# Layer-normed cross-attention with masked softmax, output projection and residual

A Trainium2 kernel in raw Bass, and a series of changes to it. Each change is traced through the code, then its result is given.

The kernel normalises and transposes `x`, projects it to queries for 8 head groups, and then runs 16 attention steps, one per group and batch, before the output projection and the residual add. In the projections and the scores, float32 operands are split into a high and a low float32r part, so that three products stand for one. In a step the tensor queue works through 8 key tiles: scores go to `SX`, the scalar queue writes their exponentials to the four-slot ring `PR`, and `values` accumulates in `PV`. Denominators gather in `SM`, partly from sums that Pool forms in `acc`; the vector queue takes row maxima from `MX` and reciprocals of `SM`, and Pool's `normalise` scales `QA`. The five queues are ordered only by semaphores that count upwards, some of them started with a few increments so that first uses of a buffer pass.

## The inputs

The reference program's inputs, by name, type and shape:

~~~text
x: float32 [2, 512, 1024]
ctx_4096: float32 [2, 1024, 1024]
mask_BxS2_bf1: bool [2, 1024]
L0_xattn_Wq: float32 [1024, 1024]
L0_xattn_Wout: float32 [1024, 1024]
L0_xattn_ln_gamma: float32 [1024]
L0_xattn_ln_beta: float32 [1024]
~~~

## The kernel

This version passes the check below.

~~~python
import numpy as np
import concourse.bass as bass
from concourse import mybir
F32 = mybir.dt.float32
F32R = mybir.dt.float32r
BF16 = mybir.dt.bfloat16
U8 = mybir.dt.uint8
ALU = mybir.AluOpType
ACT = mybir.ActivationFunctionType
BATCH, S, HID = 2, 512, 1024
T = 1024
HD = 32
P = 128
HPG = P // HD
GROUPS = HID // P
STEPS = GROUPS * BATCH
TOK = BATCH * S
TOK_TILES = TOK // P
KCH = HID // P
TT = T // P
ST = S // P
RING = 4
BIAS = 3 * HD
ROWS = BIAS + 2
SCALE = float(HD) ** -0.5
EPS = 1e-5
BIG = 3.0e38
POOL_TILES = (0, 1, 3, 4, 6)
ADDS = len(POOL_TILES) - 1
SUM_SLOT = 1
M_ITEMS = HPG * ST
EARLY = M_ITEMS // 2
def step_items(last2, last1):
    order = [("keys", 2, 0)] + [("max", 1, i) for i in range(EARLY, M_ITEMS)]
    order += [("max", 2, i) for i in range(3)]
    slots = [order[2 * s:2 * s + 2] for s in range(6)]
    slots.append([("bias", 1, 0), ("max", 2, 3), ("max", 2, 4)])
    slots.append([("max", 2, 5), ("max", 2, 6), ("max", 2, 7)])
    gone = {2} if last2 else set()
    gone |= {1, 2} if last1 else set()
    return [[i for i in s if i[1] not in gone] for s in slots]
def items_of(n):
    return step_items(n + 2 >= STEPS, n + 1 >= STEPS)
HEAD, REST = range(0, 3), range(3, TT)
PRO_VECTOR_ITEMS = 2 + M_ITEMS + EARLY
STEP_VECTOR_ITEMS = 1 + M_ITEMS
def build(nc, x, ctx, mask, wq, wout, gamma, beta, out):
    def sb(name, shape, dt):
        return nc.alloc_sbuf_tensor(name, shape, dt)
    ident = sb("ident", [P, P], F32)
    ones = sb("ones", [P, HD], F32)
    QA = sb("QA", [P, STEPS, S], F32)
    R = sb("R", [P, RING * HPG * (T + S)], F32R)
    KSZ, QSZ = HPG * T, HPG * S
    KS = [R[:, r * KSZ:(r + 1) * KSZ].rearrange("p (h t) -> p h t", h=HPG) for r in range(RING)]
    q0 = RING * KSZ
    QS = [R[:, q0 + r * QSZ:q0 + (r + 1) * QSZ].rearrange("p (h s) -> p h s", h=HPG) for r in range(RING)]
    XTh = R[:, 0:KCH * TOK].rearrange("p (k s) -> p k s", k=KCH)
    XTl = R[:, KCH * TOK:2 * KCH * TOK].rearrange("p (k s) -> p k s", k=KCH)
    w0 = 2 * KCH * TOK
    WTh = [R[:, w0 + g * HID:w0 + (g + 1) * HID].rearrange("p (k n) -> p k n", k=KCH) for g in range(2)]
    WTl = [R[:, w0 + (2 + g) * HID:w0 + (3 + g) * HID].rearrange("p (k n) -> p k n", k=KCH) for g in range(2)]
    WOh, WOl = XTh, XTl
    AH, AL = WTh, WTl
    C = [sb(f"C{r}", [P, TT, P], F32) for r in range(RING)]
    YT = [C[3][:, 4 * i:4 * i + 4, :].rearrange("p a c -> p (a c)") for i in range(2)]
    PR = sb("PR", [P, RING, HPG, S], F32)
    XS = PR[:, :, :, :].rearrange("p a b c -> p (a b c)").rearrange("p (t c) -> p t c", t=TOK_TILES)
    acc = sb("acc", [P, HPG, S], F32)
    WS = [acc[:, 2 * g:2 * g + 2, :].rearrange("p a b -> p (a b)") for g in range(2)]
    KTh = sb("KTh", [P, T], F32R)
    KTl = sb("KTl", [P, T], F32R)
    QTh = sb("QTh", [P, S], F32R)
    QTl = sb("QTl", [P, S], F32R)
    rsum = sb("rsum", [P, S], F32)
    BT = sb("BT", [2 * HPG, S], F32R)
    maskadd = sb("maskadd", [P, BATCH, T], BF16)
    maskrow = rsum[:, :].bitcast(U8).rearrange("p (b t) -> p b t", b=BATCH)
    mx = sb("mx", [P, 2, M_ITEMS], F32)
    mxh = sb("mxh", [P, 2, M_ITEMS], F32R)
    MM = sb("MM", [P, (ST - 1) * 2 * HPG + P], F32)
    aux = sb("aux", [P, P], F32)
    auxm = sb("auxm", [P, P], U8)
    cols = sb("cols", [P, P], F32)
    stats = sb("stats", [P, TOK_TILES, 2, 6], F32)
    mv = sb("mv", [P, TOK_TILES, 2], F32)
    veps = sb("veps", [P, TOK_TILES], F32)
    sd = sb("sd", [P, TOK_TILES], F32)
    rstd = sb("rstd", [P, TOK_TILES], F32)
    newt = sb("newt", [P, TOK_TILES], F32)
    nmr = sb("nmr", [P, TOK_TILES], F32)
    GAM, BET, MSK = 0, 32, 64
    MX = [nc.alloc_psum_tensor(f"MX{i}", [P, T], F32) for i in range(2)]
    SX = [nc.alloc_psum_tensor(f"SX{i}", [P, S], F32) for i in range(2)]
    PV = nc.alloc_psum_tensor("PV", [P, S], F32)
    SM = nc.alloc_psum_tensor("SM", [P, S], F32)
    QP = [PV, SM]
    sem = nc.alloc_semaphore
    const_done = sem("const_done")
    aux_in, aux_ready, aux_t, cols_ready = sem("aux_in"), sem("aux_ready"), sem("aux_t"), sem("cols_ready")
    maskrow_in, mask_ready = sem("maskrow_in"), sem("mask_ready")
    onesrow_ready, onesrow_in = sem("onesrow_ready"), sem("onesrow_in")
    x_in = [sem(f"x_in{t}") for t in range(TOK_TILES)]
    chain = sem("chain")
    var_ready, sd_ready, norm_ready, xn_ready = sem("var_ready"), sem("sd_ready"), sem("norm_ready"), sem("xn_ready")
    xt_ready, y_ready, xt_split = sem("xt_ready"), sem("y_ready"), sem("xt_split")
    w_in = [sem(f"w_in{g}") for g in range(2)]
    wt_ready, wt_hi, wt_lo, q_done, q_copied = sem("wt_ready"), sem("wt_hi"), sem("wt_lo"), sem("q_done"), sem("q_copied")
    c_in = [sem(f"c_in{r}") for r in range(RING)]
    kt_ready, kt_hi, kt_lo, qt_hi, qt_lo = sem("kt_ready"), sem("kt_hi"), sem("kt_lo"), sem("qt_hi"), sem("qt_lo")
    stack_in = [sem(f"stack_in{h}") for h in range(HPG)]
    m_ready, mx_freed, mm_ready, bt_ready, bt_done, bias_in = (
        sem("m_ready"), sem("mx_freed"), sem("mm_ready"), sem("bt_ready"), sem("bt_done"), sem("bias_in"))
    scores_ready, exp_done, tile_used, pool_used = sem("scores_ready"), sem("exp_done"), sem("tile_used"), sem("pool_used")
    gate = sem("gate")
    pv_done, pv_copied, sums_done, rsum_done, attn_done = (
        sem("pv_done"), sem("pv_copied"), sem("sums_done"), sem("rsum_done"), sem("attn_done"))
    wo_in = [sem(f"wo_in{g}") for g in range(2)]
    wo_ready, wo_hi, wo_lo = sem("wo_ready"), sem("wo_hi"), sem("wo_lo")
    xr_in = [sem(f"xr_in{q}") for q in range(2)]
    ah_done, al_done, o_ready, o_added = sem("ah_done"), sem("al_done"), sem("o_ready"), sem("o_added")
    out_in = [sem(f"out_in{q}") for q in range(2)]
    ctx_v = ctx.rearrange("b (t p) (g c) -> p b t g c", p=P, c=P)
    xt_v = x.rearrange("b (t p) c -> p (b t) c", p=P)
    out_v = out.rearrange("b (t p) c -> p (b t) c", p=P)
    wq_v = wq.rearrange("(g p) c -> p g c", p=P)
    wo_v = wout.rearrange("(g p) c -> p g c", p=P)
    QAt = QA[:, :, :].rearrange("p (g b) s -> p g (b s)", b=BATCH)
    main_loops = STEPS // RING
    with nc.Block() as block:
        @block.sync
        def _(sp):
            for t in range(4):
                sp.dma_start(XS[:, t, :], xt_v[:, t, :]).then_inc(x_in[t], 16)
            sp.dma_start(WS[0], wq_v[:, 0, :]).then_inc(w_in[0], 16)
            sp.dma_start(WS[1], wq_v[:, 1, :]).then_inc(w_in[1], 16)
            for t in range(4, TOK_TILES):
                sp.dma_start(XS[:, t, :], xt_v[:, t, :]).then_inc(x_in[t], 16)
            for n in range(3):
                sp.dma_start(C[n][:, :, :], ctx_v[:, n % BATCH, :, n // BATCH, :]).then_inc(c_in[n], 16)
            with sp.Fori(0, GROUPS // 2 - 1) as i:
                for g in range(2):
                    sp.wait_ge(wt_ready, 2 * i + g + 1)
                    sp.dma_start(WS[g], wq_v[:, bass.ds(2 * i + g + 2, 1), :].rearrange("p a c -> p (a c)")).then_inc(w_in[g], 16)
            def stack(n, u):
                r = u % RING
                sp.wait_ge(qt_hi, n + 1)
                sp.wait_ge(kt_hi, n + 1)
                sp.wait_ge(kt_lo, n + 1)
                sp.wait_ge(qt_lo, n + 1)
                for h in range(HPG):
                    own = slice(h * HD, (h + 1) * HD)
                    sp.dma_start(KS[r][0:HD, h, :].bitcast(F32), KTh[own, :].bitcast(F32)).then_inc(stack_in[h], 16)
                    sp.dma_start(KS[r][HD:2 * HD, h, :].bitcast(F32), KTl[own, :].bitcast(F32)).then_inc(stack_in[h], 16)
                    sp.dma_start(KS[r][2 * HD:3 * HD, h, :].bitcast(F32), KTh[own, :].bitcast(F32)).then_inc(stack_in[h], 16)
                    sp.dma_start(QS[r][0:HD, h, :].bitcast(F32), QTh[own, :].bitcast(F32)).then_inc(stack_in[h], 16)
                    sp.dma_start(QS[r][HD:2 * HD, h, :].bitcast(F32), QTh[own, :].bitcast(F32)).then_inc(stack_in[h], 16)
                    sp.dma_start(QS[r][2 * HD:3 * HD, h, :].bitcast(F32), QTl[own, :].bitcast(F32)).then_inc(stack_in[h], 16)
            def bias_rows(n, u):
                r = u % RING
                sp.wait_ge(bt_done, n + 1)
                for h in range(HPG):
                    sp.dma_start(QS[r][BIAS:ROWS, h, :].bitcast(F32), BT[2 * h:2 * h + 2, :].bitcast(F32)).then_inc(bias_in, 16)
            sp.wait_ge(q_done, BATCH * GROUPS)
            sp.wait_ge(onesrow_ready, 1)
            for r in range(RING):
                sp.dma_start(KS[r][BIAS:ROWS, :, :].rearrange("p h t -> p (h t)").bitcast(F32),
                             PR[0:2, 0:2, :, :].rearrange("p a b c -> p (a b c)")).then_inc(onesrow_in, 16)
            stack(0, 0)
            stack(1, 1)
            bias_rows(0, 0)
            def step(j, u, last):
                n = RING * j + u
                if not (last and u >= 1):
                    sp.wait_ge(pv_done, n)
                    m = u + 3
                    sp.dma_start(C[m % RING][:, :, :],
                                 ctx_v[:, m % BATCH, :, bass.ds(2 * j + m // BATCH, 1), :].rearrange("p t a c -> p t (a c)")
                                 ).then_inc(c_in[m % RING], 16)
                if not (last and u >= 2):
                    stack(n + 2, u + 2)
                if not (last and u >= 3):
                    bias_rows(n + 1, u + 1)
            with sp.Fori(0, main_loops - 1) as j:
                for u in range(RING):
                    step(j, u, False)
            for u in range(RING):
                step(main_loops - 1, u, True)
            sp.wait_ge(sums_done, STEPS)
            for g in range(2):
                sp.dma_start(WS[g], wo_v[:, g, :]).then_inc(wo_in[g], 16)
            for q in range(2):
                sp.dma_start(XS[:, q, :], xt_v[:, q, :]).then_inc(xr_in[q], 16)
            with sp.Fori(0, GROUPS // 2 - 1) as i:
                for g in range(2):
                    sp.wait_ge(wo_ready, 2 * i + g + 1)
                    sp.dma_start(WS[g], wo_v[:, bass.ds(2 * i + g + 2, 1), :].rearrange("p a c -> p (a c)")).then_inc(wo_in[g], 16)
            def store(t, q):
                sp.wait_ge(o_added, 2 * t + 2)
                sp.dma_start(out_v[:, bass.ds(t, 1), :].rearrange("p a c -> p (a c)"), XS[:, 2 + q, :]).then_inc(out_in[q], 16)
            with sp.Fori(0, TOK_TILES // 2 - 1) as i:
                for q in range(2):
                    t = 2 * i + q
                    store(t, q)
                    sp.dma_start(XS[:, q, :], xt_v[:, bass.ds(t + 2, 1), :].rearrange("p a c -> p (a c)")).then_inc(xr_in[q], 16)
            for q in range(2):
                store(TOK_TILES - 2 + q, q)
            for q in range(2):
                sp.wait_ge(out_in[q], 16 * TOK_TILES // 2)
        @block.gpsimd
        def _(pool):
            nc.gpsimd.memset(ident[:, :], 0.0).then_inc(const_done, 1)
            nc.gpsimd.memset(aux[:, :], 0.0).then_inc(const_done, 1)
            nc.gpsimd.memset(ones[:, :], 1.0).then_inc(const_done, 1)
            pool.wait_ge(const_done, 3)
            nc.gpsimd.affine_select(out=ident[:, :], in_=ident[:, :], compare_op=ALU.not_equal, fill=1.0,
                                    base=0, pattern=[[-1, P]], channel_multiplier=1).then_inc(const_done, 1)
            pool.dma_start(aux[GAM:GAM + KCH, :], gamma.rearrange("(k p) -> k p", p=P)).then_inc(aux_in, 16)
            pool.dma_start(aux[BET:BET + KCH, :], beta.rearrange("(k p) -> k p", p=P)).then_inc(aux_in, 16)
            pool.dma_start(auxm[MSK:MSK + BATCH * TT, :], mask.rearrange("b (t p) -> (b t) p", p=P)).then_inc(aux_in, 16)
            pool.dma_start(maskrow, mask.rearrange("b t -> (b t)").partition_broadcast(P).rearrange("p (b t) -> p b t", b=BATCH)).then_inc(maskrow_in, 16)
            nc.gpsimd.memset(MM[:, :], 0.0).then_inc(const_done, 1)
            pool.wait_ge(xt_ready, BATCH * KCH)
            nc.gpsimd.memset(PR[0:2, 0:2, :, :], 1.0).then_inc(onesrow_ready, 1)
            def query_low(n):
                pool.wait_ge(qt_hi, n + 1)
                pool.sem_inc(gate, 1)
                nc.gpsimd.tensor_tensor(QTl[:, :], QA[:, bass.ds(n, 1), :].rearrange("p a s -> p (a s)"),
                                        QTh[:, :].bitcast(F32), ALU.subtract).then_inc(qt_lo, 1)
            pool.wait_ge(q_copied, 2 + BATCH * GROUPS)
            query_low(0)
            query_low(1)
            pool.sem_inc(pool_used, ADDS)
            def normalise(n):
                pool.wait_ge(pv_copied, n + 1)
                pool.wait_ge(rsum_done, 4 * (n + 1))
                pool.sem_inc(gate, 1)
                at = QA[:, bass.ds(n, 1), :].rearrange("p a s -> p (a s)")
                nc.gpsimd.tensor_tensor(at, at, rsum[:, :], ALU.mult).then_inc(attn_done, 1)
            def add_probs(n, k):
                first, tt = POOL_TILES[0], POOL_TILES[k + 1]
                if k == 0:
                    pool.wait_ge(sums_done, n)
                else:
                    pool.wait_ge(pool_used, ADDS * n + ADDS + k)
                pool.wait_ge(exp_done, 2 + TT * HPG * n + HPG * (tt + 1))
                a = PR[:, first % RING, :, :] if k == 0 else acc[:, :, :]
                nc.gpsimd.tensor_tensor(acc[:, :, :], a, PR[:, tt % RING, :, :], ALU.add).then_inc(pool_used, 1)
            def step(j, u, last):
                n = RING * j + u
                for k in range(1, ADDS):
                    add_probs(n, k)
                if not (last and u >= 1):
                    query_low(n + 3)
                if not (last and u >= 3):
                    add_probs(n + 1, 0)
                normalise(n)
            query_low(2)
            add_probs(0, 0)
            with pool.Fori(0, main_loops - 1) as j:
                for u in range(RING):
                    step(j, u, False)
            for u in range(RING):
                step(main_loops - 1, u, True)
        @block.scalar
        def _(act):
            for b in range(BATCH):
                act.wait_ge(var_ready, b + 1)
                ts = slice(b * ST, (b + 1) * ST)
                nc.scalar.activation(sd[:, ts], veps[:, ts], ACT.Sqrt).then_inc(sd_ready, 1)
                act.wait_ge(norm_ready, b + 1)
                for t in range(b * ST, (b + 1) * ST):
                    nc.scalar.activation(XS[:, t, :], XS[:, t, :], ACT.Identity, scale=rstd[:, t:t + 1],
                                         bias=nmr[:, t:t + 1]).then_inc(xn_ready, 1)
                if b == 0:
                    act.wait_ge(cols_ready, 1)
                for k in range(KCH):
                    i = b * KCH + k
                    act.wait_ge(xt_ready, i + 1)
                    if i >= 2:
                        act.wait_ge(xt_split, i - 1)
                    nc.scalar.activation(YT[i % 2], SX[i % 2][:, :], ACT.Identity, scale=cols[:, GAM + k:GAM + k + 1],
                                         bias=cols[:, BET + k:BET + k + 1]).then_inc(y_ready, 1)
            def wt_high(g, par):
                act.wait_ge(wt_ready, g + 1)
                nc.scalar.activation(WTh[par].rearrange("p k n -> p (k n)"), MX[par][:, :], ACT.Copy).then_inc(wt_hi, 1)
            def q_copy(g):
                for b in range(BATCH):
                    act.wait_ge(q_done, 2 * g + b + 1)
                    nc.scalar.activation(QA[:, bass.ds(BATCH * g + b, 1), :].rearrange("p a s -> p (a s)"),
                                         QP[b][:, :], ACT.Copy).then_inc(q_copied, 1)
            act.sem_inc(q_copied, 2)
            wt_high(0, 0)
            def q_group(g, par, more):
                if more:
                    act.wait_ge(q_done, 2 * g)
                    wt_high(g + 1, 1 - par)
                q_copy(g)
            with act.Fori(0, GROUPS // 2 - 1) as i:
                for par in range(2):
                    q_group(2 * i + par, par, True)
            q_group(GROUPS - 2, 0, True)
            q_group(GROUPS - 1, 1, False)
            def key_high(n, par):
                act.wait_ge(kt_ready, n + 1)
                for h in range(HPG):
                    act.wait_ge(stack_in[h], 96 * n)
                nc.scalar.activation(KTh[:, :], MX[par][:, :], ACT.Copy).then_inc(kt_hi, 1)
            def bias_copy(n, par):
                act.wait_ge(bt_ready, n + 1)
                act.wait_ge(bias_in, 64 * n)
                nc.scalar.activation(BT[:, :], MX[par][0:2 * HPG, 0:S], ACT.Copy).then_inc(bt_done, 1)
            def exps(n, u, tt, pair):
                for h in (2 * pair, 2 * pair + 1):
                    q = TT * HPG * n + HPG * tt + h
                    if h == 0:
                        act.wait_ge(tile_used, TT * n + tt + 1)
                        old, m = (tt - RING, n) if tt >= RING else (tt + RING, n - 1)
                        if old in POOL_TILES:
                            act.wait_ge(pool_used, ADDS * m + ADDS + max(POOL_TILES.index(old), 1))
                    act.wait_ge(scores_ready, q + 1)
                    b = u % BATCH
                    nc.scalar.activation(PR[:, tt % RING, h, :], SX[h % 2][:, :], ACT.Exp, scale=SCALE,
                                         bias=cols[:, MSK + b * TT + tt:MSK + b * TT + tt + 1]).then_inc(exp_done, 1)
            key_high(0, 0)
            key_high(1, 1)
            act.sem_inc(exp_done, 2)
            bias_copy(0, 0)
            def pv_copy(n):
                act.wait_ge(pv_done, n + 1)
                nc.scalar.activation(QA[:, bass.ds(n, 1), :].rearrange("p a s -> p (a s)"), PV[:, :], ACT.Copy).then_inc(pv_copied, 1)
            def slots(n, u, items, which, first=False):
                at = 1 + sum(len(i) for i in items[:which[0]])
                for tt in which:
                    exps(n, u, tt, 0)
                    for kind, a, i in items[tt]:
                        if kind == "keys":
                            key_high(n + a, at % 2)
                        if kind == "bias":
                            bias_copy(n + a, at % 2)
                        at += 1
                    exps(n, u, tt, 1)
                    if tt == 0 and not first:
                        pv_copy(n - 1)
            slots(0, 0, step_items(False, False), HEAD, first=True)
            with act.Fori(0, main_loops - 1) as j:
                for u in range(RING):
                    slots(RING * j + u, u, step_items(False, False), REST)
                    slots(RING * j + u + 1, u + 1, step_items(False, False), HEAD)
            for n in range(STEPS - RING, STEPS):
                slots(n, n % RING, items_of(n), REST)
                if n < STEPS - 1:
                    slots(n + 1, (n + 1) % RING, items_of(n + 1), HEAD)
            pv_copy(STEPS - 1)
            with act.Fori(0, GROUPS // 2) as i:
                for par in range(2):
                    o = 2 * i + par
                    act.wait_ge(wo_ready, o + 1)
                    nc.scalar.activation(WOh[:, :, bass.ds(o * P, P)], MX[par][:, :].rearrange("p (g n) -> p g n", n=P),
                                         ACT.Copy).then_inc(wo_hi, 1)
        @block.vector
        def _(dve):
            links = [0]
            def link(ins):
                links[0] += 1
                ins.then_inc(chain, 1)
                dve.wait_ge(chain, links[0])
            for b in range(BATCH):
                ts = slice(b * ST, (b + 1) * ST)
                for t in range(b * ST, (b + 1) * ST):
                    dve.wait_ge(x_in[t], 16)
                    for half in range(2):
                        ins = nc.vector.bn_stats(stats[:, t, half, :], XS[:, t, half * 512:(half + 1) * 512])
                link(ins)
                for t in range(b * ST, (b + 1) * ST):
                    ins = nc.vector.bn_aggr(mv[:, t, :], stats[:, t, :, :].rearrange("p a b -> p (a b)"))
                link(ins)
                nc.vector.tensor_scalar(veps[:, ts], mv[:, ts, 1], EPS, None, ALU.add).then_inc(var_ready, 1)
                if b == 0:
                    dve.wait_ge(aux_in, 48)
                    dve.wait_ge(const_done, 5)
                    nc.vector.tensor_scalar(aux[MSK:MSK + BATCH * TT, :], auxm[MSK:MSK + BATCH * TT, :], BIG, -BIG,
                                            ALU.mult, ALU.add).then_inc(aux_ready, 1)
                    dve.wait_ge(aux_t, 1)
                    nc.vector.tensor_copy(cols[:, :], MX[1][:, 0:P]).then_inc(cols_ready, 1)
                dve.wait_ge(sd_ready, b + 1)
                link(nc.vector.reciprocal(rstd[:, ts], sd[:, ts]))
                link(nc.vector.tensor_tensor(newt[:, ts], rstd[:, ts], rstd[:, ts], ALU.mult))
                link(nc.vector.tensor_tensor(newt[:, ts], newt[:, ts], veps[:, ts], ALU.mult))
                link(nc.vector.tensor_scalar(newt[:, ts], newt[:, ts], -0.5, 1.5, ALU.mult, ALU.add))
                link(nc.vector.tensor_tensor(rstd[:, ts], rstd[:, ts], newt[:, ts], ALU.mult))
                nc.vector.scalar_tensor_tensor(nmr[:, ts], mv[:, ts, 0], -1.0, rstd[:, ts], ALU.mult, ALU.mult).then_inc(norm_ready, 1)
                for k in range(KCH):
                    i = b * KCH + k
                    dst = slice(b * S, (b + 1) * S)
                    dve.wait_ge(y_ready, i + 1)
                    link(nc.vector.tensor_copy(XTh[:, k, dst], YT[i % 2]))
                    nc.vector.tensor_tensor(XTl[:, k, dst], YT[i % 2], XTh[:, k, dst].bitcast(F32), ALU.subtract).then_inc(xt_split, 1)
            def w_low(g, par):
                dve.wait_ge(wt_hi, g + 1)
                nc.vector.tensor_tensor(WTl[par].rearrange("p k n -> p (k n)"), MX[par][:, :],
                                        WTh[par].rearrange("p k n -> p (k n)").bitcast(F32), ALU.subtract).then_inc(wt_lo, 1)
            w_low(0, 0)
            with dve.Fori(0, GROUPS // 2 - 1) as i:
                for par in range(2):
                    w_low(2 * i + par + 1, 1 - par)
            w_low(GROUPS - 1, 1)
            for b in range(BATCH):
                dve.wait_ge(maskrow_in, 16)
                ins = nc.vector.tensor_scalar(maskadd[:, b, :], maskrow[:, b, :], BIG, -BIG, ALU.mult, ALU.add)
            link(ins)
            def query_high(n):
                for h in range(HPG):
                    dve.wait_ge(stack_in[h], 96 * n)
                nc.vector.tensor_copy(QTh[:, :], QA[:, bass.ds(n, 1), :].rearrange("p a s -> p (a s)")).then_inc(qt_hi, 1)
            def key_low(n, par):
                dve.wait_ge(kt_hi, n + 1)
                nc.vector.tensor_tensor(KTl[:, :], MX[par][:, :], KTh[:, :].bitcast(F32), ALU.subtract).then_inc(kt_lo, 1)
                dve.wait_ge(kt_lo, n + 1)
                dve.sem_inc(mx_freed, 1)
            def maximum(n, u, i, par):
                h, st = divmod(i, ST)
                c = st * HPG + h
                dve.wait_ge(m_ready, M_ITEMS * n + i + 1)
                dve.sem_inc(gate, 1)
                nc.vector.tensor_tensor_reduce(out=MX[par][:, :], in0=MX[par][:, :], in1=maskadd[:, u % BATCH, :], scale=1.0,
                                               scalar=-BIG, op0=ALU.add, op1=ALU.max,
                                               accum_out=mx[:, u % 2, c:c + 1]).then_inc(mx_freed, 1)
            def bias_columns(n, u, freed):
                dve.wait_ge(mx_freed, freed)
                dve.wait_ge(bt_ready, n)
                nc.vector.tensor_scalar(mxh[:, u % 2, :], mx[:, u % 2, :], -1.0, None, ALU.mult).then_inc(mm_ready, 1)
                dve.wait_ge(mm_ready, 3 * n + 1)
                hi = mxh[:, u % 2, :].bitcast(F32)
                cols_of = MM[:, 0:ST * 2 * HPG].rearrange("p (s h a) -> p s h a", h=HPG, a=2)
                nc.vector.tensor_copy(cols_of[:, :, :, 0], hi.rearrange("p (s h) -> p s h", h=HPG)).then_inc(mm_ready, 1)
                nc.vector.scalar_tensor_tensor(cols_of[:, :, :, 1], mx[:, u % 2, :].rearrange("p (s h) -> p s h", h=HPG), -1.0,
                                               hi.rearrange("p (s h) -> p s h", h=HPG), ALU.mult, ALU.subtract).then_inc(mm_ready, 1)
            def recip(n, piece):
                dve.wait_ge(sums_done, n + 1)
                if piece == 0:
                    dve.wait_ge(attn_done, n)
                at = slice(piece * P, (piece + 1) * P)
                nc.vector.reciprocal(rsum[:, at], SM[:, at]).then_inc(rsum_done, 1)
            dve.wait_ge(q_copied, 2 + BATCH * GROUPS)
            query_high(0)
            key_low(0, 0)
            query_high(1)
            key_low(1, 1)
            for i in range(M_ITEMS):
                maximum(0, 0, i, i % 2)
            bias_columns(0, 0, 2 + M_ITEMS)
            for i in range(EARLY):
                maximum(1, 1, i, (i + 1) % 2)
            def slots(n, u, items, which, first=False):
                before = [i for slot in items[:which[0]] for i in slot]
                at = 1 + len(before)
                freed = PRO_VECTOR_ITEMS + STEP_VECTOR_ITEMS * n + sum(i[0] != "bias" for i in before)
                pieces = {SUM_SLOT: [0, 1], SUM_SLOT + 1: [2, 3]}
                if which is HEAD and any(i[0] == "keys" for i in items[0]):
                    query_high(n + 2)
                for tt in which:
                    left = [] if first else pieces.get(tt, [])
                    for kind, a, i in items[tt]:
                        if kind == "keys":
                            key_low(n + a, at % 2)
                            freed = freed + 1
                        if kind == "max":
                            maximum(n + a, u + a, i, at % 2)
                            freed = freed + 1
                            if i == M_ITEMS - 1:
                                bias_columns(n + a, u + a, freed)
                        at += 1
                        if left:
                            recip(n - 1, left.pop(0))
                    for piece in left:
                        recip(n - 1, piece)
            slots(0, 0, step_items(False, False), HEAD, first=True)
            with dve.Fori(0, main_loops - 1) as j:
                for u in range(RING):
                    slots(RING * j + u, u, step_items(False, False), REST)
                    slots(RING * j + u + 1, u + 1, step_items(False, False), HEAD)
            for n in range(STEPS - RING, STEPS):
                slots(n, n % RING, items_of(n), REST)
                if n < STEPS - 1:
                    slots(n + 1, (n + 1) % RING, items_of(n + 1), HEAD)
            for piece in range(4):
                recip(STEPS - 1, piece)
            dve.sem_inc(wo_lo, 2)
            with dve.Fori(0, GROUPS // 2) as i:
                for par in range(2):
                    o = 2 * i + par
                    dve.wait_ge(wo_hi, o + 1)
                    nc.vector.tensor_tensor(WOl[:, :, bass.ds(o * P, P)], MX[par][:, :].rearrange("p (g n) -> p g n", n=P),
                                            WOh[:, :, bass.ds(o * P, P)].bitcast(F32), ALU.subtract).then_inc(wo_lo, 1)
            dve.wait_ge(attn_done, STEPS)
            def split_attn(t, q):
                src = QAt[:, :, bass.ds(t * P, P)]
                nc.vector.tensor_copy(AH[q][:, :, :], src).then_inc(ah_done, 1)
                dve.wait_ge(ah_done, t + 1)
                nc.vector.tensor_tensor(AL[q][:, :, :], src, AH[q][:, :, :].bitcast(F32), ALU.subtract).then_inc(al_done, 1)
            def add_residual(t, i, q):
                dve.wait_ge(xr_in[q], 16 * (i + 1))
                dve.wait_ge(out_in[q], 16 * i)
                for half in range(2):
                    dve.wait_ge(o_ready, 2 * t + half + 1)
                    cs = slice(half * 512, (half + 1) * 512)
                    nc.vector.tensor_tensor(XS[:, 2 + q, cs], XS[:, q, cs], MX[q][:, cs], ALU.add).then_inc(o_added, 1)
            split_attn(0, 0)
            split_attn(1, 1)
            with dve.Fori(0, TOK_TILES // 2 - 1) as i:
                for q in range(2):
                    add_residual(2 * i + q, i, q)
                    split_attn(2 * i + q + 2, q)
            for q in range(2):
                add_residual(TOK_TILES - 2 + q, TOK_TILES // 2 - 1, q)
        @block.tensor
        def _(pe):
            pe.wait_ge(const_done, 5)
            pe.wait_ge(aux_ready, 1)
            nc.tensor.transpose(MX[1][:, 0:P], aux[:, :], ident[:, :]).then_inc(aux_t, 1)
            def wt_transposes(g, par, rows_in):
                pe.wait_ge(w_in[par], rows_in)
                for k in range(KCH):
                    ins = nc.tensor.transpose(MX[par][:, k * P:(k + 1) * P], WS[par][:, k * P:(k + 1) * P], ident[:, :])
                ins.then_inc(wt_ready, 1)
            wt_transposes(0, 0, 16)
            for b in range(BATCH):
                pe.wait_ge(xn_ready, (b + 1) * ST)
                for k in range(KCH):
                    i = b * KCH + k
                    if i >= 2:
                        pe.wait_ge(y_ready, i - 1)
                    for t in range(ST):
                        ins = nc.tensor.transpose(SX[i % 2][:, t * P:(t + 1) * P], XS[:, b * ST + t, k * P:(k + 1) * P], ident[:, :])
                    ins.then_inc(xt_ready, 1)
            def project(g, par):
                for b in range(BATCH):
                    pe.wait_ge(q_copied, 2 * g + b + 1)
                    toks = slice(b * S, (b + 1) * S)
                    ops = [(WTh, XTh), (WTl, XTh), (WTh, XTl)]
                    for k in range(KCH):
                        for o, (w, v) in enumerate(ops):
                            ins = nc.tensor.matmul(QP[b][:, :], w[par][:, k, :], v[:, k, toks],
                                                   start=(k == 0 and o == 0), stop=(k == KCH - 1 and o == 2))
                    ins.then_inc(q_done, 1)
            pe.wait_ge(cols_ready, 1)
            pe.wait_ge(xt_split, BATCH * KCH)
            def q_group(g, i, par, more):
                if more:
                    pe.wait_ge(wt_lo, g)
                    wt_transposes(g + 1, 1 - par, 16 * (i + 1 + par))
                pe.wait_ge(wt_lo, g + 1)
                project(g, par)
            with pe.Fori(0, GROUPS // 2 - 1) as i:
                for par in range(2):
                    q_group(2 * i + par, i, par, True)
            q_group(GROUPS - 2, GROUPS // 2 - 1, 0, True)
            q_group(GROUPS - 1, GROUPS // 2 - 1, 1, False)
            def keys_item(n, u, par, loads):
                pe.wait_ge(c_in[u % RING], 16 * loads)
                for t in range(TT):
                    ins = nc.tensor.transpose(MX[par][:, t * P:(t + 1) * P], C[u % RING][:, t, :], ident[:, :])
                ins.then_inc(kt_ready, 1)
            def max_item(n, u, i, par):
                h, st = divmod(i, ST)
                if st == 0:
                    pe.wait_ge(stack_in[h], 96 * (n + 1))
                for half in range(2):
                    cs = slice(half * 512, (half + 1) * 512)
                    ins = nc.tensor.matmul(MX[par][:, cs], QS[u % RING][0:BIAS, h, st * P:(st + 1) * P],
                                           KS[u % RING][0:BIAS, h, cs], start=True, stop=True)
                ins.then_inc(m_ready, 1)
            def bias_item(n, par):
                pe.wait_ge(mm_ready, 3 * (n + 1))
                for st in range(ST):
                    ins = nc.tensor.transpose(MX[par][:, st * P:(st + 1) * P], MM[:, st * 2 * HPG:st * 2 * HPG + P], ident[:, :])
                ins.then_inc(bt_ready, 1)
            def scores(n, u, tt, h):
                q = TT * HPG * n + HPG * tt + h
                pe.wait_ge(exp_done, q + 1)
                nc.tensor.matmul(SX[h % 2][:, :], KS[u % RING][0:ROWS, h, tt * P:(tt + 1) * P], QS[u % RING][0:ROWS, h, :],
                                 start=True, stop=True).then_inc(scores_ready, 1)
            def sum_probs(tile, start, stop):
                for h in range(HPG):
                    ins = nc.tensor.matmul(SM[h * HD:(h + 1) * HD, :], ones[:, :], tile(h), start=start, stop=stop,
                                           skip_group_check=True)
                return ins
            def values(n, u, tt):
                pe.wait_ge(exp_done, 2 + TT * HPG * n + HPG * (tt + 1))
                if tt == 0:
                    pe.wait_ge(pv_copied, n)
                for h in range(HPG):
                    ins = nc.tensor.matmul(PV[h * HD:(h + 1) * HD, :], C[u % RING][:, tt, h * HD:(h + 1) * HD],
                                           PR[:, tt % RING, h, :], start=(tt == 0), stop=(tt == TT - 1), skip_group_check=True)
                if tt == TT - 1:
                    ins.then_inc(pv_done, 1)
                if tt not in POOL_TILES:
                    if tt == min(set(range(TT)) - set(POOL_TILES)):
                        pe.wait_ge(rsum_done, 4 * n)
                        ins = sum_probs(lambda h: PR[:, tt % RING, h, :], True, False)
                    else:
                        ins = sum_probs(lambda h: PR[:, tt % RING, h, :], False, False)
                    ins.then_inc(tile_used, 1)
                elif tt != TT - 1:
                    ins.then_inc(tile_used, 1)
            def last_sum(n):
                pe.wait_ge(pool_used, ADDS * n + 2 * ADDS)
                sum_probs(lambda h: acc[:, h, :], False, True).then_inc(sums_done, 1)
            pe.wait_ge(q_copied, 2 + BATCH * GROUPS)
            keys_item(0, 0, 0, 1)
            keys_item(1, 1, 1, 1)
            for i in range(M_ITEMS):
                pe.wait_ge(mx_freed, i + 1)
                max_item(0, 0, i, i % 2)
            pe.wait_ge(mx_freed, M_ITEMS + 1)
            bias_item(0, 0)
            for i in range(EARLY):
                if i == 1:
                    pe.wait_ge(bt_done, 1)
                else:
                    pe.wait_ge(mx_freed, M_ITEMS + 2 if i == 0 else M_ITEMS + 1 + i)
                max_item(1, 1, i, (i + 1) % 2)
            pe.sem_inc(tile_used, RING)
            pe.wait_ge(onesrow_in, 16 * RING)
            def slots(n, u, loads, items, which, first=False):
                before = [i for slot in items[:which[0]] for i in slot]
                freed = PRO_VECTOR_ITEMS + STEP_VECTOR_ITEMS * n + sum(i[0] != "bias" for i in before)
                kinds = ["max", "max"] + [i[0] for i in before]
                def mx_item(kind, a, i, freed):
                    if kinds[-2] == "bias":
                        pe.wait_ge(bt_done, n + 2)
                    else:
                        pe.wait_ge(mx_freed, freed - (1 if kinds[-1] != "bias" else 0))
                    par = (len(kinds) - 1) % 2
                    if kind == "keys":
                        keys_item(n + a, u + a, par, loads)
                    elif kind == "bias":
                        bias_item(n + a, par)
                    else:
                        max_item(n + a, u + a, i, par)
                    kinds.append(kind)
                    return freed + (kind != "bias")
                if which is HEAD:
                    pe.wait_ge(bias_in, 64 * (n + 1))
                for tt in which:
                    scores(n, u, tt, 0)
                    scores(n, u, tt, 1)
                    for it in items[tt][:1]:
                        freed = mx_item(*it, freed)
                    if tt >= 1:
                        values(n, u, tt - 1)
                    elif not first:
                        values(n - 1, u + RING - 1, TT - 1)
                    if tt == SUM_SLOT and not first:
                        last_sum(n - 1)
                    scores(n, u, tt, 2)
                    scores(n, u, tt, 3)
                    for it in items[tt][1:]:
                        freed = mx_item(*it, freed)
            slots(0, 0, 1, step_items(False, False), HEAD, first=True)
            with pe.Fori(0, main_loops - 1) as j:
                for u in range(RING):
                    slots(RING * j + u, u, None, step_items(False, False), REST)
                    slots(RING * j + u + 1, u + 1, j + 1 + (u + 3) // RING, step_items(False, False), HEAD)
            for n in range(STEPS - RING, STEPS):
                slots(n, n % RING, None, items_of(n), REST)
                if n < STEPS - 1:
                    slots(n + 1, (n + 1) % RING, (n + 3) // RING + 1, items_of(n + 1), HEAD)
            values(STEPS - 1, RING - 1, TT - 1)
            last_sum(STEPS - 1)
            pe.wait_ge(bt_done, STEPS)
            pe.wait_ge(mx_freed, PRO_VECTOR_ITEMS + STEP_VECTOR_ITEMS * (STEPS - 2) + EARLY)
            with pe.Fori(0, GROUPS // 2) as i:
                for par in range(2):
                    o = 2 * i + par
                    pe.wait_ge(wo_in[par], 16 * (i + 1))
                    pe.wait_ge(wo_lo, o + 1)
                    for k in range(KCH):
                        ins = nc.tensor.transpose(MX[par][:, k * P:(k + 1) * P], WS[par][:, k * P:(k + 1) * P], ident[:, :])
                    ins.then_inc(wo_ready, 1)
            pe.wait_ge(wo_lo, 2 + GROUPS)
            def project_out(t, q):
                pe.wait_ge(al_done, t + 1)
                for half in range(2):
                    cs = slice(half * 512, (half + 1) * 512)
                    ops = [(AH, WOh), (AL, WOh), (AH, WOl)]
                    for g in range(GROUPS):
                        for o, (a, w) in enumerate(ops):
                            ins = nc.tensor.matmul(MX[q][:, cs], a[q][:, g, :], w[:, g, cs],
                                                   start=(g == 0 and o == 0), stop=(g == GROUPS - 1 and o == 2))
                    ins.then_inc(o_ready, 1)
            with pe.Fori(0, TOK_TILES // 2) as i:
                for q in range(2):
                    project_out(2 * i + q, q)
_INS = ["x", "ctx_4096", "mask_BxS2_bf1", "L0_xattn_Wq", "L0_xattn_Wout", "L0_xattn_ln_gamma", "L0_xattn_ln_beta"]
def kernel(**inputs):
    import numpy as _np
    import concourse.bacc as _bacc
    from concourse import mybir as _mybir
    from concourse.bass_utils import run_bass_kernel_spmd as _run
    nc = _bacc.Bacc("TRN2", target_bir_lowering=False, num_devices=1)
    arrays, args = {}, []
    for name in _INS:
        a = _np.ascontiguousarray(inputs[name])
        if a.dtype == _np.bool_:
            a = a.view(_np.uint8)
        arrays[f"in_{name}"] = a
        args.append(nc.dram_tensor(f"in_{name}", a.shape, _mybir.dt.from_np(a.dtype), kind="ExternalInput").ap())
    out = nc.dram_tensor("out_0", (BATCH, S, HID), F32, kind="ExternalOutput").ap()
    build(nc, *args, out)
    r = _run(nc, [arrays], core_ids=[0])
    return r.results[0]["out_0"]
~~~

## The check

Each version is built for the chip and then run in the instruction-level simulator with its race detector on. The run must end, and the outputs must be finite and agree with the reference within bounds. A version can fail by a data race (a PSUM bank conflict among them), a semaphore race, a deadlock, NaN or inf, wrong values, a read of memory that it has not written, or a refusal by the build. The simulator fills memory that was never written with NaN and refuses most reads of bytes that still belong to an earlier tile.

## Change 1, to the kernel above

~~~diff
--- before.py
+++ after.py
@@ -161,7 +161,7 @@
                 sp.wait_ge(bt_done, n + 1)
                 for h in range(HPG):
                     sp.dma_start(QS[r][BIAS:ROWS, h, :].bitcast(F32), BT[2 * h:2 * h + 2, :].bitcast(F32)).then_inc(bias_in, 16)
-            sp.wait_ge(q_done, BATCH * GROUPS)
+            sp.wait_ge(q_done, 1 + BATCH * GROUPS)
             sp.wait_ge(onesrow_ready, 1)
             for r in range(RING):
                 sp.dma_start(KS[r][BIAS:ROWS, :, :].rearrange("p h t -> p (h t)").bitcast(F32),
@@ -172,7 +172,7 @@
             def step(j, u, last):
                 n = RING * j + u
                 if not (last and u >= 1):
-                    sp.wait_ge(pv_done, n)
+                    sp.wait_ge(pv_done, 1 + n)
                     m = u + 3
                     sp.dma_start(C[m % RING][:, :, :],
                                  ctx_v[:, m % BATCH, :, bass.ds(2 * j + m // BATCH, 1), :].rearrange("p t a c -> p t (a c)")
@@ -209,6 +209,7 @@
                 sp.wait_ge(out_in[q], 16 * TOK_TILES // 2)
         @block.gpsimd
         def _(pool):
+            pool.sem_inc(attn_done, 1)
             nc.gpsimd.memset(ident[:, :], 0.0).then_inc(const_done, 1)
             nc.gpsimd.memset(aux[:, :], 0.0).then_inc(const_done, 1)
             nc.gpsimd.memset(ones[:, :], 1.0).then_inc(const_done, 1)
@@ -233,7 +234,7 @@
             pool.sem_inc(pool_used, ADDS)
             def normalise(n):
                 pool.wait_ge(pv_copied, n + 1)
-                pool.wait_ge(rsum_done, 4 * (n + 1))
+                pool.wait_ge(rsum_done, 1 + 4 * (n + 1))
                 pool.sem_inc(gate, 1)
                 at = QA[:, bass.ds(n, 1), :].rearrange("p a s -> p (a s)")
                 nc.gpsimd.tensor_tensor(at, at, rsum[:, :], ALU.mult).then_inc(attn_done, 1)
@@ -286,14 +287,14 @@
                 nc.scalar.activation(WTh[par].rearrange("p k n -> p (k n)"), MX[par][:, :], ACT.Copy).then_inc(wt_hi, 1)
             def q_copy(g):
                 for b in range(BATCH):
-                    act.wait_ge(q_done, 2 * g + b + 1)
+                    act.wait_ge(q_done, 1 + 2 * g + b + 1)
                     nc.scalar.activation(QA[:, bass.ds(BATCH * g + b, 1), :].rearrange("p a s -> p (a s)"),
                                          QP[b][:, :], ACT.Copy).then_inc(q_copied, 1)
             act.sem_inc(q_copied, 2)
             wt_high(0, 0)
             def q_group(g, par, more):
                 if more:
-                    act.wait_ge(q_done, 2 * g)
+                    act.wait_ge(q_done, 1 + 2 * g)
                     wt_high(g + 1, 1 - par)
                 q_copy(g)
             with act.Fori(0, GROUPS // 2 - 1) as i:
@@ -327,7 +328,7 @@
             act.sem_inc(exp_done, 2)
             bias_copy(0, 0)
             def pv_copy(n):
-                act.wait_ge(pv_done, n + 1)
+                act.wait_ge(pv_done, 1 + n + 1)
                 nc.scalar.activation(QA[:, bass.ds(n, 1), :].rearrange("p a s -> p (a s)"), PV[:, :], ACT.Copy).then_inc(pv_copied, 1)
             def slots(n, u, items, which, first=False):
                 at = 1 + sum(len(i) for i in items[:which[0]])
@@ -361,6 +362,8 @@
         @block.vector
         def _(dve):
             links = [0]
+            dve.sem_inc(wt_lo, 1)
+            dve.sem_inc(rsum_done, 1)
             def link(ins):
                 links[0] += 1
                 ins.then_inc(chain, 1)
@@ -439,7 +442,7 @@
             def recip(n, piece):
                 dve.wait_ge(sums_done, n + 1)
                 if piece == 0:
-                    dve.wait_ge(attn_done, n)
+                    dve.wait_ge(attn_done, 1 + n)
                 at = slice(piece * P, (piece + 1) * P)
                 nc.vector.reciprocal(rsum[:, at], SM[:, at]).then_inc(rsum_done, 1)
             dve.wait_ge(q_copied, 2 + BATCH * GROUPS)
@@ -493,22 +496,26 @@
                     dve.wait_ge(wo_hi, o + 1)
                     nc.vector.tensor_tensor(WOl[:, :, bass.ds(o * P, P)], MX[par][:, :].rearrange("p (g n) -> p g n", n=P),
                                             WOh[:, :, bass.ds(o * P, P)].bitcast(F32), ALU.subtract).then_inc(wo_lo, 1)
-            dve.wait_ge(attn_done, STEPS)
+            dve.wait_ge(attn_done, 1 + STEPS)
             def split_attn(t, q):
                 src = QAt[:, :, bass.ds(t * P, P)]
                 nc.vector.tensor_copy(AH[q][:, :, :], src).then_inc(ah_done, 1)
                 dve.wait_ge(ah_done, t + 1)
                 nc.vector.tensor_tensor(AL[q][:, :, :], src, AH[q][:, :, :].bitcast(F32), ALU.subtract).then_inc(al_done, 1)
-            def add_residual(t, i, q):
+            def add_residual(t, i, q, stored=True):
                 dve.wait_ge(xr_in[q], 16 * (i + 1))
-                dve.wait_ge(out_in[q], 16 * i)
+                if stored:
+                    dve.wait_ge(out_in[q], 16 * i)
                 for half in range(2):
                     dve.wait_ge(o_ready, 2 * t + half + 1)
                     cs = slice(half * 512, (half + 1) * 512)
                     nc.vector.tensor_tensor(XS[:, 2 + q, cs], XS[:, q, cs], MX[q][:, cs], ALU.add).then_inc(o_added, 1)
             split_attn(0, 0)
             split_attn(1, 1)
-            with dve.Fori(0, TOK_TILES // 2 - 1) as i:
+            for q in range(2):
+                add_residual(q, 0, q, stored=False)
+                split_attn(q + 2, q)
+            with dve.Fori(1, TOK_TILES // 2 - 1) as i:
                 for q in range(2):
                     add_residual(2 * i + q, i, q)
                     split_attn(2 * i + q + 2, q)
@@ -516,6 +523,8 @@
                 add_residual(TOK_TILES - 2 + q, TOK_TILES // 2 - 1, q)
         @block.tensor
         def _(pe):
+            pe.sem_inc(q_done, 1)
+            pe.sem_inc(pv_done, 1)
             pe.wait_ge(const_done, 5)
             pe.wait_ge(aux_ready, 1)
             nc.tensor.transpose(MX[1][:, 0:P], aux[:, :], ident[:, :]).then_inc(aux_t, 1)
@@ -548,9 +557,9 @@
             pe.wait_ge(xt_split, BATCH * KCH)
             def q_group(g, i, par, more):
                 if more:
-                    pe.wait_ge(wt_lo, g)
+                    pe.wait_ge(wt_lo, 1 + g)
                     wt_transposes(g + 1, 1 - par, 16 * (i + 1 + par))
-                pe.wait_ge(wt_lo, g + 1)
+                pe.wait_ge(wt_lo, 1 + g + 1)
                 project(g, par)
             with pe.Fori(0, GROUPS // 2 - 1) as i:
                 for par in range(2):
@@ -597,7 +606,7 @@
                     ins.then_inc(pv_done, 1)
                 if tt not in POOL_TILES:
                     if tt == min(set(range(TT)) - set(POOL_TILES)):
-                        pe.wait_ge(rsum_done, 4 * n)
+                        pe.wait_ge(rsum_done, 1 + 4 * n)
                         ins = sum_probs(lambda h: PR[:, tt % RING, h, :], True, False)
                     else:
                         ins = sum_probs(lambda h: PR[:, tt % RING, h, :], False, False)
~~~

It adds one increment to `attn_done`, `wt_lo`, `rsum_done`, `q_done` and `pv_done`, raises waits on them by one, and peels the first `add_residual` pass without its `out_in` wait. Two things are to be checked: whether every wait on these five semaphores keeps the meaning it had before the extra increment, and whether the peeled pass and `Fori` from 1 cover each `add_residual` and `split_attn` tile once.

Each extra `sem_inc` stands near the head of the queue that also makes the real increments: Pool for `attn_done`, vector for `wt_lo` and `rsum_done`, tensor for `q_done` and `pv_done`. No wait precedes it, so it always runs, and a count of 1 + k is reached only with k real increments.

The waits are: `q_done` on sync (17, for 16 projections), in `q_copy` and in the scalar `q_group`; `pv_done` in sync's `step` and in `pv_copy`; `attn_done` in `recip` and ahead of `split_attn`; `wt_lo` twice in the tensor `q_group`, at most 9 for 8 `w_low` calls; `rsum_done` in `normalise` and `values`. Each carries the added 1, and no other line waits on these five.

The peeled pass adds tiles 0 and 1 and splits 2 and 3. `dve.Fori(1, TOK_TILES // 2 - 1)` takes i = 1, 2: it adds 2 to 5 and splits 4 to 7. The tail adds 6 and 7, and splits 0 and 1 stand in front. The dropped wait was for `16 * 0`, so it held nothing back.

Verdict: it passes the check.

Result: the version passed the check.

## Change 2, to the kernel above

~~~diff
--- before.py
+++ after.py
@@ -516,6 +516,8 @@
                 add_residual(TOK_TILES - 2 + q, TOK_TILES // 2 - 1, q)
         @block.tensor
         def _(pe):
+            pe.sem_inc(q_done, 1)
+            pe.sem_inc(pv_done, 1)
             pe.wait_ge(const_done, 5)
             pe.wait_ge(aux_ready, 1)
             nc.tensor.transpose(MX[1][:, 0:P], aux[:, :], ident[:, :]).then_inc(aux_t, 1)
@@ -548,9 +550,9 @@
             pe.wait_ge(xt_split, BATCH * KCH)
             def q_group(g, i, par, more):
                 if more:
-                    pe.wait_ge(wt_lo, g)
+                    pe.wait_ge(wt_lo, 1 + g)
                     wt_transposes(g + 1, 1 - par, 16 * (i + 1 + par))
-                pe.wait_ge(wt_lo, g + 1)
+                pe.wait_ge(wt_lo, 1 + g + 1)
                 project(g, par)
             with pe.Fori(0, GROUPS // 2 - 1) as i:
                 for par in range(2):
~~~

It adds one increment each to `q_done` and `pv_done` at the start of the tensor queue and raises the `wt_lo` waits in its `q_group` by one. Two things are to be checked: whether the increments of `wt_lo` reach the largest value `q_group` waits for, and whether the waits on `q_done` and `pv_done` still pass only after the matmuls they guard have finished.

`wt_lo` is raised only by `w_low`: once before the loop, six times in it and once after, 8 in all. `q_group(GROUPS - 1, ...)` now waits for 1 + 7 + 1 = 9, which never comes. That wait stands behind the projections of groups 0 to 6, so something earlier is met first.

`q_copy(0)` with b = 0 waits for `q_done` of 1, and `pe.sem_inc(q_done, 1)` supplies it before any matmul. In the scalar queue this copy directly follows `wt_high(1, 1)`. The tensor queue enters `project(0, 0)` only at `wt_lo` 2, that is after `w_low(1, 1)`, and that subtraction waits for `wt_hi` 2, raised by the completion of `wt_high(1, 1)`.

So when `wt_high(1, 1)` ends, the scalar queue goes straight on to read `QP[0]`, which is `PV`, while the first matmul into it must still wait for a 1024-column vector subtraction. No earlier line writes `PV`, so the copy reads memory never written. The wait of `pv_copy(0)` for `pv_done` of 1, later in the queue, is likewise met by the extra increment.

Verdict: it reads memory that it has not written, or goes out of bounds.

Result: the version read memory that it had not written, or went out of bounds.

~~~text
RuntimeError: Attempt to read data for psum tensor PV (id: 5) accessed memory that's uninitialized
~~~

## Change 3, on top of change 1

~~~diff
--- before.py
+++ after.py
@@ -234,7 +234,7 @@
             pool.sem_inc(pool_used, ADDS)
             def normalise(n):
                 pool.wait_ge(pv_copied, n + 1)
-                pool.wait_ge(rsum_done, 1 + 4 * (n + 1))
+                pool.wait_ge(rsum_done, 4 * (n + 1))
                 pool.sem_inc(gate, 1)
                 at = QA[:, bass.ds(n, 1), :].rearrange("p a s -> p (a s)")
                 nc.gpsimd.tensor_tensor(at, at, rsum[:, :], ALU.mult).then_inc(attn_done, 1)
@@ -287,7 +287,7 @@
                 nc.scalar.activation(WTh[par].rearrange("p k n -> p (k n)"), MX[par][:, :], ACT.Copy).then_inc(wt_hi, 1)
             def q_copy(g):
                 for b in range(BATCH):
-                    act.wait_ge(q_done, 1 + 2 * g + b + 1)
+                    act.wait_ge(q_done, 2 * g + b + 1)
                     nc.scalar.activation(QA[:, bass.ds(BATCH * g + b, 1), :].rearrange("p a s -> p (a s)"),
                                          QP[b][:, :], ACT.Copy).then_inc(q_copied, 1)
             act.sem_inc(q_copied, 2)
~~~

It lowers by one the value that `normalise` waits for on `rsum_done` and the value that `q_copy` waits for on `q_done`. Two things are to be checked: whether `q_copy` reads `QP[b]` only after the last matmul of `project` for that group and batch, and whether `normalise` reads `rsum` only after all four `recip` pieces of its step are written.

`project(0, 0)` with b = 0 issues 24 matmuls into `QP[0]`, which is `PV`, and the last raises `q_done`. The tensor queue has already raised it by 1 at its head. `q_copy(0)` with b = 0 now waits for 2 * 0 + 0 + 1 = 1, so it passes without any matmul done.

The last order the scalar queue holds is `wt_ready` 2, in `wt_high(1, 1)`; it comes from transposes that stand before `project(0, 0)`. The tensor queue needs `wt_lo` 2, the extra one plus `w_low(0, 0)`, and `q_copied` 1, which `act.sem_inc(q_copied, 2)` has met. Copy and matmuls therefore run unordered on `PV`, 512 float32 columns and one whole bank. The Trainium skill, page "PSUM — Partial Sum Buffer", says that such a pair is not arbitrated and collides.

`normalise(n)` now waits for 4n + 4. With the extra 1 that means 4n + 3 `recip` writes, so the fourth piece of `rsum` is not ordered before its read. This second fault lies after the whole query projection and is met later.

Verdict: it fails with a data race.

Result: the version failed with a data race.

~~~text
PsumBankConflict: PSUM bank conflict (core 0): Activation READ(PV) and the earlier PE WRITE(PV) both use PSUM bank 6, partitions 0-31, and nothing orders them: the earlier instruction is PE instruction #84 and engine Activation is only synchronized with PE instructions through #81. Two engines may not access one 2048-byte PSUM bank within the same 32-partition quadrant at the same time, reads included and whether or not their bytes overlap (here partitions 0-127 on PE and 0-127 on Activation): the bank is one single-ported RAM per partition and the hardware does not arbitrate. On trn2 the NEFF runs to completion and NRT reports TRAINIUM_NC_ERROR_TYPE_PSUM_COLLISION (NRT_EXEC_COMPLETED_WITH_ERR, code 1004), a colliding read can return corrupted data and a colliding Activation or DVE write is mostly dropped; measured for every pairing of a PE write, an Activation read or write and a DVE read or write in one block, clean across quadrants and across banks. Order the two with a semaphore wait, or put them on different banks. (neuron-cc's scheduler fences such pairs, in a pass concourse does not run; Tile serializes the accesses to each PSUM bank.)
[cut]
~~~

## Change 4, on top of change 1

~~~diff
--- before.py
+++ after.py
@@ -442,7 +442,7 @@
             def recip(n, piece):
                 dve.wait_ge(sums_done, n + 1)
                 if piece == 0:
-                    dve.wait_ge(attn_done, 1 + n)
+                    dve.wait_ge(attn_done, n)
                 at = slice(piece * P, (piece + 1) * P)
                 nc.vector.reciprocal(rsum[:, at], SM[:, at]).then_inc(rsum_done, 1)
             dve.wait_ge(q_copied, 2 + BATCH * GROUPS)
@@ -496,7 +496,7 @@
                     dve.wait_ge(wo_hi, o + 1)
                     nc.vector.tensor_tensor(WOl[:, :, bass.ds(o * P, P)], MX[par][:, :].rearrange("p (g n) -> p g n", n=P),
                                             WOh[:, :, bass.ds(o * P, P)].bitcast(F32), ALU.subtract).then_inc(wo_lo, 1)
-            dve.wait_ge(attn_done, 1 + STEPS)
+            dve.wait_ge(attn_done, STEPS)
             def split_attn(t, q):
                 src = QAt[:, :, bass.ds(t * P, P)]
                 nc.vector.tensor_copy(AH[q][:, :, :], src).then_inc(ah_done, 1)
~~~

It lowers by one the values that `recip` and the vector queue ahead of `split_attn` wait for on `attn_done`. Two things are to be checked: whether `split_attn` reads `QA` only after `normalise` of the last step has written it, and whether `recip` overwrites `rsum` only after `normalise` of the previous step has read it.

`normalise` makes 16 increments of `attn_done`, and Pool's first line makes one more. A count of `STEPS` = 16 therefore needs only `normalise(0)` to `normalise(14)`. `normalise(15)` writes `QA[:, 15, :]`, group 7 of batch 1.

`QAt` puts batch 0 in token tiles 0 to 3 and batch 1 in 4 to 7, so splits 0 to 3 do not touch that slice. `split_attn(4, 0)`, in the first trip of `dve.Fori(1, ...)`, reads its first 128 columns. The vector queue's latest other link to Pool runs through `sums_done` and `pool_used` to `add_probs(15, 3)`, which precedes `normalise(15)`. `xr_in`, `out_in` and `o_ready` depend on no wait for `normalise(15)`. The `tensor_copy` reads `QA` unordered with Pool's write of it.

In `recip(n, 0)` the lowered count covers `normalise` only to n - 2. `sums_done` n + 1 still needs `add_probs(n, 3)`, queued after `normalise(n - 1)`. By the Trainium skill, page "GPSIMD Engine Reference", each core finishes its share before taking the next instruction, so the reads of `rsum` are over. This place holds; the first does not.

Verdict: it fails with a data race.

Result: the version failed with a data race.

~~~text
RaceCondition: Single-core race (core 0)
READ(QA) without proper synchronization with prior op WRITE(QA) which is Pool instruction #111, but this READ is only synchronized with Pool instructions through #110.
Prior Instruction I-821 :  PL TensorTensor out=[dt.float32@QA_set+7680:[[8192, 128], [1, 512]]] in=[dt.float32@QA_set+7680:[[8192, 128], [1, 512]], dt.float32@rsum_set:[[512, 128], [1, 512]]] op=AluOpType.mult  update:S[attn_done]++1
Current Instruction I-3198 : DVE TensorCopy out=[dt.float32r@R_set+16384:[[24576, 128], [1, 1024]]] in=[dt.float32@QA_set:R[DVE_tmp_3205][[8192, 128], [1024, 8], [1, 128]]]  update:S[ah_done]++1
~~~

## Change 5, on top of change 1

~~~diff
--- before.py
+++ after.py
@@ -502,20 +502,16 @@
                 nc.vector.tensor_copy(AH[q][:, :, :], src).then_inc(ah_done, 1)
                 dve.wait_ge(ah_done, t + 1)
                 nc.vector.tensor_tensor(AL[q][:, :, :], src, AH[q][:, :, :].bitcast(F32), ALU.subtract).then_inc(al_done, 1)
-            def add_residual(t, i, q, stored=True):
+            def add_residual(t, i, q):
                 dve.wait_ge(xr_in[q], 16 * (i + 1))
-                if stored:
-                    dve.wait_ge(out_in[q], 16 * i)
+                dve.wait_ge(out_in[q], 16 * i)
                 for half in range(2):
                     dve.wait_ge(o_ready, 2 * t + half + 1)
                     cs = slice(half * 512, (half + 1) * 512)
                     nc.vector.tensor_tensor(XS[:, 2 + q, cs], XS[:, q, cs], MX[q][:, cs], ALU.add).then_inc(o_added, 1)
             split_attn(0, 0)
             split_attn(1, 1)
-            for q in range(2):
-                add_residual(q, 0, q, stored=False)
-                split_attn(q + 2, q)
-            with dve.Fori(1, TOK_TILES // 2 - 1) as i:
+            with dve.Fori(0, TOK_TILES // 2 - 1) as i:
                 for q in range(2):
                     add_residual(2 * i + q, i, q)
                     split_attn(2 * i + q + 2, q)
@@ -604,14 +600,15 @@
                                            PR[:, tt % RING, h, :], start=(tt == 0), stop=(tt == TT - 1), skip_group_check=True)
                 if tt == TT - 1:
                     ins.then_inc(pv_done, 1)
+                if tt in POOL_TILES:
+                    ins.then_inc(tile_used, 1)
+            def direct_sum(n, tt):
                 if tt not in POOL_TILES:
                     if tt == min(set(range(TT)) - set(POOL_TILES)):
                         pe.wait_ge(rsum_done, 1 + 4 * n)
                         ins = sum_probs(lambda h: PR[:, tt % RING, h, :], True, False)
                     else:
                         ins = sum_probs(lambda h: PR[:, tt % RING, h, :], False, False)
-                    ins.then_inc(tile_used, 1)
-                elif tt != TT - 1:
                     ins.then_inc(tile_used, 1)
             def last_sum(n):
                 pe.wait_ge(pool_used, ADDS * n + 2 * ADDS)
@@ -654,19 +651,23 @@
                     pe.wait_ge(bias_in, 64 * (n + 1))
                 for tt in which:
                     scores(n, u, tt, 0)
-                    scores(n, u, tt, 1)
                     for it in items[tt][:1]:
                         freed = mx_item(*it, freed)
+                    scores(n, u, tt, 1)
                     if tt >= 1:
                         values(n, u, tt - 1)
                     elif not first:
                         values(n - 1, u + RING - 1, TT - 1)
+                    scores(n, u, tt, 2)
+                    for it in items[tt][1:]:
+                        freed = mx_item(*it, freed)
+                    scores(n, u, tt, 3)
+                    if tt >= 1:
+                        direct_sum(n, tt - 1)
+                    elif not first:
+                        direct_sum(n - 1, TT - 1)
                     if tt == SUM_SLOT and not first:
                         last_sum(n - 1)
-                    scores(n, u, tt, 2)
-                    scores(n, u, tt, 3)
-                    for it in items[tt][1:]:
-                        freed = mx_item(*it, freed)
             slots(0, 0, 1, step_items(False, False), HEAD, first=True)
             with pe.Fori(0, main_loops - 1) as j:
                 for u in range(RING):
@@ -677,6 +678,7 @@
                 if n < STEPS - 1:
                     slots(n + 1, (n + 1) % RING, (n + 3) // RING + 1, items_of(n + 1), HEAD)
             values(STEPS - 1, RING - 1, TT - 1)
+            direct_sum(STEPS - 1, TT - 1)
             last_sum(STEPS - 1)
             pe.wait_ge(bt_done, STEPS)
             pe.wait_ge(mx_freed, PRO_VECTOR_ITEMS + STEP_VECTOR_ITEMS * (STEPS - 2) + EARLY)
~~~

It moves the direct `SM` sums from `values` into `direct_sum`, reorders `scores`, `mx_item` and `last_sum` within a slot, and folds the peeled `add_residual` pass back into its loop. Two things are to be checked: whether `tile_used` rises in tile order, each time after the last tensor-queue read of that `PR` tile, and whether no wait in `mx_item` or `last_sum` depends on work queued behind it.

In slot `tt`, `values` and `direct_sum` take tile `tt - 1`, and in slot 0 the previous step's tile 7. Tiles 0, 1, 3, 4, 6 raise `tile_used` on the last `values` matmul, and `direct_sum` does nothing for them. Tiles 2, 5, 7 raise it on the last `direct_sum` matmul, after their `values`. That is one increment per tile, in tile order; the Trainium skill, page "TensorE: Matmul & The Clock Gate", has matmuls complete in program order.

`mx_item` waits for the item two back; the `c_in`, `stack_in` and `mm_ready` waits inside the items rest on work of earlier slots. Slot 1's second item, now ahead of `last_sum(n - 1)`, needs slot 0's last item, which vector frees before `recip(n - 1, 0)`. Slot 2's second item does need that `recip`, but `last_sum` is queued earlier. `key_high` and `bias_copy` stand behind exponentials 0 and 1 of their slot; scores 0 and 1 precede every item that waits for them. `last_sum` needs Pool adds of tiles up to 6 of the step before, whose scores are long issued. `direct_sum(n, 2)` waits for `recip` only in slot 3.

The folded loop adds tiles 0 to 5, the tail 6 and 7; i = 0 waits for zero.

Verdict: it passes the check.

Result: the version passed the check.

## Change 6, on top of change 1

~~~diff
--- before.py
+++ after.py
@@ -294,7 +294,7 @@
             wt_high(0, 0)
             def q_group(g, par, more):
                 if more:
-                    act.wait_ge(q_done, 1 + 2 * g)
+                    act.wait_ge(q_done, 2 * g)
                     wt_high(g + 1, 1 - par)
                 q_copy(g)
             with act.Fori(0, GROUPS // 2 - 1) as i:
~~~

It lowers by one the value of `q_done` that the scalar queue's `q_group` waits for before it calls `wt_high(g + 1, 1 - par)`. Two things are to be checked: whether every matmul of `project(g - 1, 1 - par)` has read `WTh[1 - par]` before `wt_high` overwrites it, and whether `q_copy(g - 1)`, earlier in that queue, waits for both batches of that projection.

`project(g - 1, 1 - par)` runs 24 matmuls for each of two batches, 16 of the 24 reading `WTh[1 - par]`. The last matmul of each batch raises `q_done`, and matmuls complete in program order. With the one extra increment, the second batch is finished when `q_done` reads 1 + 2 * g. The lowered wait for 2 * g would by itself leave that batch open.

The scalar queue reaches this wait only after `q_group(g - 1, ...)`, which ends in `q_copy(g - 1)`. There b = 1 waits for 1 + 2 * (g - 1) + 1 + 1 = 2 * g + 1, so both batches are covered. A wait blocks everything behind it in its queue, so `wt_high(g + 1, 1 - par)` is issued with `q_done` already at 2 * g + 1 or more; the lowered wait is met on arrival and is not what protects `WTh`.

At g = 0 no `q_copy` stands in front. There `wt_high(1, 1)` makes the first write of `WTh[1]`, with no matmul yet to read it, and it still waits for `wt_ready` 2 before it reads `MX[1]`.

Verdict: it passes the check.

Result: the version passed the check.
